# A change to a kernel

A Trainium2 kernel in raw Bass. Each change is traced through the code before it is run; then its result is given, and at the end why.

## The inputs

From the reference program:

~~~python
kernel_name = 'mk_vit_tower_d1_tok_img256_r4_7624f6'
~~~

The reference program's inputs, by name, type and shape:

~~~text
x: float32 [4, 64, 64, 64]
L0_tok_conv1_w: float32 [16, 64]
L0_tok_conv1_b: float32 [16]
L0_tok_bn_gamma: float32 [16]
L0_tok_bn_beta: float32 [16]
L0_tok_bn_mean: float32 [16]
L0_tok_bn_var: float32 [16]
L0_tok_conv2_w: float32 [9, 16]
L0_tok_conv2_b: float32 [9]
L0_attn_Wq: float32 [64, 64]
L0_attn_bq: float32 [64]
L0_attn_Wk: float32 [64, 64]
L0_attn_bk: float32 [64]
L0_attn_Wv: float32 [64, 64]
L0_attn_bv: float32 [64]
L0_attn_Wo: float32 [64, 64]
L0_attn_bo: float32 [64]
L0_ffn_gate_w: float32 [64, 8]
L0_ffn_gate_b: float32 [8]
L0_ffn_w1: float32 [8, 64, 256]
L0_ffn_b1: float32 [8, 256]
L0_ffn_w2: float32 [8, 256, 64]
L0_ffn_b2: float32 [8, 64]
~~~

## The kernel

This version passes the check below. Parts that the changes do not touch are left out, as marked.

~~~python
from contextlib import ExitStack
import numpy as np
import concourse.bass as bass
from concourse import mybir
F32 = mybir.dt.float32
F32R = mybir.dt.float32r
F16 = mybir.dt.float16
I32 = mybir.dt.int32
ALU = mybir.AluOpType
ACT = mybir.ActivationFunctionType
AX = mybir.AxisListType
P = 128
LN_EPS = 1e-5
BN_EPS = 1e-5
class Order:
    def __init__(self, eng, sem, base):
        self.eng, self.sem, self.base, self.n = eng, sem, base, 0
    def did(self, ins):
        ins.then_inc(self.sem, 1)
        self.n += 1
        return self.n
    def need(self, n):
        self.eng.wait_ge(self.sem, self.base + n)
    def then(self, ins):
        self.need(self.did(ins))
def tower(nc, x, conv1_w, conv1_b, bn_gamma, bn_beta, bn_mean, bn_var, conv2_w, conv2_b,
          Wq, bq, Wk, bk, Wv, bv, Wo, bo, gate_w, gate_b, w1, b1, w2, b2, out, slots_x):
    B, C, HH, WW = x.shape
    CR = conv1_w.shape[0]
    TAPS = conv2_w.shape[0]
    D = WW
    S = C * HH
    N = S // P
    RH = HH // 2
    E = gate_w.shape[1]
    F = w1.shape[2]
    CAP = -(-5 * B * S // (4 * E))
    GQ = 512
    G = S // GQ
    QT = GQ // P
    KC = S // 512
    STEPS = N // 2
    SCALE = float(D) ** -0.5
    LIFT = 8.0 * float(np.log(2.0)) / SCALE
    assert (B, C, HH, WW, CR, TAPS, E, F) == (4, 64, 64, 64, 16, 9, 8, 256)
    HALF = RH * WW
    PCH = HALF // 512
    FC = F // P
    CH = CAP // 512
    assert CH * 512 == CAP
    CENTER_FIRST = [4, 0, 1, 2, 3, 5, 6, 7, 8]
    FR = 20
    NOBODY = float(2 ** 20)
    LAG = 3
    MASK = LAG + 1
    PLAIN = ["", "", "", "aaa", "aaa", "aa", "a", "aaa", "aaa", "aa", "aaa", "aa", "aaa", "aaa", "aa", "aa", ""]
    RING = {
        "plain": PLAIN, "norm": PLAIN, "root": PLAIN, "last": [""] * 17,
        "taps": ["", "tt", "tt", "tt", "taa", "aaa", "ta", "aaa", "taa", "aaa", "aaa", "aaa", "aaa", "aaa", "aaa", "aaa", ""],
        "keys": ["", "", "k", "", "aaak", "aaa", "ak", "aaa", "aa", "k", "aaak", "aaa", "aak", "aaa", "ak", "aaa", "akaaaa"],
        "logits": ["", "", "", "", "aaal", "aaal", "aaal", "aaal", "aaal", "aaal", "aaal", "aaal", "aaa", "aaa", "aa", "", "c"],
    }
    BANK = {
# ... lines 64 to 69 left out
    RP = 4
    R32 = 4
    XR = CH
    BANK["norm"] = BANK["root"] = BANK["plain"]
    with ExitStack() as ctx:
        ctx.enter_context(nc.allow_non_contiguous_dma(reason="small weights, loaded once"))
        def sb(name, shape, dt=F32):
            return ctx.enter_context(nc.sbuf_tensor(name, shape, dt))
        def psum(name, shape):
            return ctx.enter_context(nc.psum_tensor(name, shape, F32))
        def sem(name):
            return ctx.enter_context(nc.semaphore(name))
# ... lines 82 to 85 left out
        ps_m = psum("ps_m", [P, 512])
        ident = sb("ident", [P, P])
        before = sb("before", [P, P])
# ... lines 89 to 95 left out
        wg = sb("wg", [P, D + 2])
# ... lines 97 to 116 left out
        y32 = sb("y32", [P, 512])
        tmp = sb("tmp", [P, 2, 8, WW])
# ... lines 119 to 133 left out
        live_q = sb("live_q", [65, GQ])
        live = sb("live", [65, 2, GQ])
# ... lines 136 to 140 left out
        oT = sb("oT", [P, GQ])
# ... lines 142 to 181 left out
        y_ready = sem("y_ready")
        s_tap = sem("s_tap")
# ... lines 184 to 202 left out
        a_used = sem("a_used")
        max_ready = sem("max_ready")
        mrow_full = sem("mrow_full")
        mrow_ready = sem("mrow_ready")
        s_full = sem("s_full")
        ph_ready = sem("ph_ready")
        pl_ready = sem("pl_ready")
        av_done = sem("av_done")
        oT_ready = sem("oT_ready")
        live_in = sem("live_in")
        post_full = sem("post_full")
        s_dve2 = sem("s_dve2")
        h_ready = sem("h_ready")
        lg_centred = sem("lg_centred")
        lg_exp = sem("lg_exp")
        s_dve3 = sem("s_dve3")
# ... lines 219 to 244 left out
        def wait_apart(eng, semaphore, value):
            eng.wait_ge(semaphore, value)
            eng.sem_inc(waits[eng.engine], 1)
        TAP_ENTRIES = PCH * TAPS
        KEY_ENTRIES = KC + QT * KC
        START = TAP_ENTRIES + KEY_ENTRIES
        count = {kind: len("".join(RING[kind])) for kind in RING}
        ROUND = 4 * count["taps"] + count["norm"] + count["root"] + count["keys"] + count["logits"]
# ... lines 253 to 280 left out
        def entries(kind, j):
            before_j = "".join(RING[kind][:j])
            for i, what in enumerate(RING[kind][j]):
                seen = before_j + RING[kind][j][:i]
                yield len(seen), what, seen.count(what)
        FILLS = E * CAP // (FR * P)
        N_CONST = 10 + 4 * 8 + 2 + 5
        ND1 = TAPS
# ... lines 289 to 291 left out
        ROUNDS = B + 1
# ... lines 293 to 320 left out
            def load_x(b):
                for half in range(2):
                    lo = 0 if half == 0 else RH - 1
                    sp.dma_start(
                        xh[half:P:2, 1 - half:RH + 2 - half, :],
                        x[bass.ds(b, 1), :, lo:lo + RH + 1, :].rearrange("a c r w -> (a c) r w")).then_inc(x_in, 16)
                    sp.dma_start(
                        xc[C * half:C * (half + 1), :],
                        x[bass.ds(b, 1), :, RH * half:RH * (half + 1), :].rearrange("a c r w -> (a c) (r w)"),
                    ).then_inc(x_in, 16)
            def store_h(b):
                wait_apart(sp, h_ready, G * (b + 1))
                sp.dma_start(out[bass.ds(b, 1)].rearrange("a (p n) d -> p (a n) d", p=P),
                             h[:, bass.ds(b % 2 * N, N), :]).then_inc(stored, 16)
                wait_apart(sp, stored, (b + 1) * 16)
                sp.sem_inc(h_free, 1)
# ... lines 337 to 366 left out
        def _(pool):
# ... lines 368 to 390 left out
            def put(at, rows):
                pool.indirect_dma_start(slots_x, bass.IndirectOffsetOnAxis(ap=at, axis=0),
                                        rows, None, bounds_check=E * CAP - 1,
                                        oob_is_err=False).then_inc(put_done, 16)
            PUT_AT = (1, 2, 4, 6, 8, 10, 12, 13)
# ... lines 396 to 412 left out
            def finish(base):
                wait_apart(pool, put_ready, B + 1)
                for n in range(N):
                    put(put_at[:, n:n + 1], xw[:, n, :])
# ... lines 417 to 432 left out
        def _(pe):
# ... lines 434 to 440 left out
            def q_product(t, g):
                for part in range(2):
                    mm = pe.matmul(ps_m[:], wq_p[:, part, :], xT[:, bass.ds(g * GQ, GQ)], start=(part == 0),
                                   stop=(part == 1))
                mm.then_inc(q_full, 1)
            def ring_free(base, p):
                if p >= 2:
                    pe.wait_ge(a_used, base + p - 1)
            def a_product(base, p, par, a):
                ring_free(base, p)
                qt, kc = a % QT, a // QT
                pe.matmul(ps_a[:, p % 2, :], q1[:, par, qt * P:(qt + 1) * P], kh[:, kc * 512:(kc + 1) * 512],
                          start=True, stop=True).then_inc(a_full, 1)
            def tap_product(base, p, par, k):
                ring_free(base, p)
                for part in range(2):
                    mm = pe.matmul(ps_a[:, p % 2, :], tapw[:, part, CENTER_FIRST[k], :, :], y[:, par, :],
                                   start=(part == 0), stop=(part == 1))
                mm.then_inc(a_full, 1)
            def k_product(base, p, im, c):
                ring_free(base, p)
                pe.wait_ge(xt_ready, KC * im + c + 1)
                for part in range(2):
                    mm = pe.matmul(ps_a[:, p % 2, :], wk_p[:, part, :], xT[:, c * 512:(c + 1) * 512],
                                   start=(part == 0), stop=(part == 1))
                mm.then_inc(a_full, 1)
            def logits_product(base, p, im, c):
                ring_free(base, p)
                pe.wait_ge(x2_ready, KC * im + c + 1)
                for n in range(4):
                    mm = pe.matmul(ps_a[:, p % 2, n * 2 * E:(n + 1) * 2 * E], y[:, c % 2, n * P:(n + 1) * P], gw_p[:],
                                   start=True, stop=True)
                mm.then_inc(a_full, 1)
            def count_product(base, p, im):
                ring_free(base, p)
                pe.wait_ge(cp_ready, im + 1)
                pe.matmul(ps_a[:, p % 2, 0:E], before[:], cum[:, 1, N - 1, :], start=True, stop=False)
                pe.matmul(ps_a[:, p % 2, 0:E], ones[:], carry[:], start=False, stop=True).then_inc(a_full, 1)
            def conv_product(im, i):
                pe.wait_ge(x_in, 64 * (im + 1))
                pe.matmul(ps_m[:], w1bd[:], xc[:, bass.ds(i * 512, 512)], start=True, stop=True).then_inc(conv1, 1)
            def transposed(c, full):
                for n in range(4):
                    mm = pe.transpose(ps_m[:, n * P:(n + 1) * P],
                                      xhl[:, 4 * c + n, :, :].rearrange("p t d -> p (t d)"), ident[:])
                mm.then_inc(full, 1)
            def max_rows(t):
                pe.wait_ge(max_ready, t + 1)
                pe.matmul(ps_m[D:D + QT, 0:P], rowmax[:], ident[:], start=True, stop=True).then_inc(mrow_full, 1)
            def start():
                pe.wait_ge(s_dset, 10)
                conv_product(0, 0)
                for i in range(PCH):
                    pe.wait_ge(y_ready, i + 1)
                    if i + 1 < PCH:
                        conv_product(0, i + 1)
                    for k in range(TAPS):
                        tap_product(0, i * TAPS + k, i % 2, k)
                pe.wait_ge(xn_ready, 1)
                transposed(0, xt_full)
                pe.wait_ge(xt_ready, 1)
                q_product(0, 0)
                pe.wait_ge(q_ready, 1)
                for c in range(KC):
                    if c >= 1:
                        pe.wait_ge(xt_ready, c + 1)
                    if c + 1 < KC:
                        transposed(c + 1, xt_full)
                    p = TAP_ENTRIES + c * (QT + 1)
                    k_product(0, p, 0, c)
                    pe.wait_ge(kh_ready, c + 1)
                    for i in range(QT):
                        a_product(0, p + 1 + i, 0, c * QT + i)
                max_rows(0)
            def weigh(t0, j, part, im=None):
                src, ready = ((ph, ph_ready), (pl, pl_ready))[part]
                if im is not None and j % 4 == 0 and part == 0:
                    pe.wait_ge(xs_ready, 4 * im + j // 4 + 1)
                pe.wait_ge(ready, t0 + j + 1)
                for i in range(2):
                    mm = pe.matmul(ps_o[:], xs[:, 2 * j + i, :], src[:, j % RP, i * 512:(i + 1) * 512],
                                   start=(j == 0 and i == 0 and part == 0), stop=(j == STEPS - 1 and i == 1 and part == 1))
                if part:
                    mm.then_inc(av_done, 1)
            def project(t):
                pe.wait_ge(live_in, t + 1)
                for qt in range(QT):
                    mm = pe.matmul(ps_m[:, qt * (D + 2):(qt + 1) * (D + 2)], oT[:, qt * P:(qt + 1) * P], wg[:],
                                   start=True, stop=True)
                mm.then_inc(post_full, 1)
            def bank(im, g, kind, j, before_it):
                what = BANK[kind][j]
                t = im * G + g
                if what == "conv":
                    pe.wait_ge(mrow_ready, t + 1)
                    conv_product(im + 1, g - 1)
                    return
                if before_it is None:
                    wait_apart(pe, mrow_ready, t + 1)
                elif before_it == "conv":
                    pe.wait_ge(y_ready, PCH * (im + 1) + g)
                elif before_it == "q":
                    wait_apart(pe, q_ready, t + 2)
                elif before_it == "post":
                    wait_apart(pe, h_ready, t)
                elif kind == "keys":
                    wait_apart(pe, xt_ready, KC * (im + 1) + int(before_it[1]) + 1)
                else:
                    wait_apart(pe, x2_ready, KC * (im - 1) + int(before_it[1]) + 1)
                if what == "q":
                    if kind == "keys":
                        pe.wait_ge(xt_ready, KC * (im + 1) + 1)
                    q_product(t + 1, 0 if kind == "keys" else g + 1)
                elif what == "post":
                    project(t - 1)
                elif kind == "keys":
                    if what == "T0":
                        wait_apart(pe, xn_ready, im + 2)
                    transposed(int(what[1]), xt_full)
                else:
                    if what in ("T0", "T6"):
                        wait_apart(pe, x2_split, 2 * (im - 1) + 1 + (what == "T6"))
                    transposed(int(what[1]), x2_full)
            def ring(im, g, par, kind, base, p, what, n):
                nxt = im + 1 if kind == "keys" else im
                if what == "a":
                    if n == 0:
                        pe.wait_ge(q_ready, im * G + g + 2)
                    if kind == "keys" and n % QT == 0:
                        pe.wait_ge(kh_ready, KC * nxt + n // QT + 1)
                    a_product(base, p, 1 - par, n)
                elif what == "t":
                    if n == 0:
                        pe.wait_ge(y_ready, PCH * (im + 1) + g)
                    tap_product(base, p, 1 - par, n)
                elif what == "k":
                    k_product(base, p, nxt, n)
                elif what == "l":
                    logits_product(base, p, im - 1, n)
                else:
                    count_product(base, p, im - 1)
            def group(im, g, par, kind, base, more):
                t0 = (im * G + g) * STEPS
                first = isinstance(g, int) and g == 0
                last_bank = None
                if -1 in BANK[kind]:
                    bank(im, g, kind, -1, None)
                    last_bank = BANK[kind][-1]
                for j in range(STEPS):
                    if j >= LAG:
                        lagged = (t0, j - LAG)
                    else:
                        lagged = None if first else (t0 - STEPS, STEPS - LAG + j)
                    pe.wait_ge(ph_ready, t0 + j - 1) if j >= 2 or not (first and kind == "plain") else None
                    if j == 0:
                        pe.wait_ge(mrow_ready, im * G + g + 1)
                    here = list(entries(kind, j))
                    for i in range(4):
                        if i < 2:
# ... lines 600 to 603 left out
                            if i == 1:
                                mm.then_inc(s_full, 1)
                        elif lagged is not None:
                            if j == LAG and i == 2 and not first:
                                pe.wait_ge(oT_ready, im * G + g)
                            weigh(*lagged, i - 2, im if first else None)
                        if i == 1 and j in BANK[kind] and not (BANK[kind][j] == "post" and kind == "plain" and first):
                            bank(im, g, kind, j, last_bank)
                            last_bank = BANK[kind][j]
                        if i < len(here):
                            p, what, n = here[i]
                            ring(im, g, par, kind, base, p, what, n)
                if kind == "keys":
                    for i, (p, what, n) in enumerate(entries(kind, STEPS)):
# ... lines 618 to 623 left out
                    for p, what, n in entries(kind, STEPS):
                        ring(im, g, par, kind, base, p, what, n)
            def finish(base):
                t0 = (B * G - 1) * STEPS
                for i in range(2 * LAG):
                    weigh(t0, STEPS - LAG + i // 2, i % 2)
                project(B * G - 1)
                for c in range(KC):
                    if c == 0:
                        pe.wait_ge(h_ready, B * G)
                        pe.wait_ge(x2_split, 2 * B - 1)
                    else:
                        pe.wait_ge(x2_ready, KC * (B - 1) + c)
                    if c == 6:
                        pe.wait_ge(x2_split, 2 * B)
                    transposed(c, x2_full)
                    if c >= 1:
                        logits_product(base, c - 1, B - 1, c - 1)
                logits_product(base, KC - 1, B - 1, KC - 1)
                count_product(base, KC, B - 1)
            stream(pe, start, group, finish)
            with pe.Fori(0, E // 2) as pair:
                def turn_in(c):
                    k = pair * (2 * CH) + c
                    wait_apart(pe, xmhl_ready, k + 1)
                    for i in range(4):
                        mm = pe.transpose(ps_a[:, c % 2, i * P:(i + 1) * P],
                                          xmhl[:, i, :, :].rearrange("p t d -> p (t d)"), ident[:])
                    mm.then_inc(xmT_full, 1)
                def hidden(c):
                    k = pair * (2 * CH) + c
                    if c % CH == 0:
                        pe.wait_ge(w_ready, pair * 2 + c // CH + 1)
                    pe.wait_ge(xmT_ready, k + 1)
                    for f in range(FC):
                        for part in range(2):
                            mm = pe.matmul(ps_s[:, 2 * (c % 2) + f, :], w1p[:, c // CH, part, f * P:(f + 1) * P],
                                           xmT[:, c % 2, :], start=(part == 0), stop=(part == 1))
                        mm.then_inc(hid_full, 1)
                def result(c):
                    k = pair * (2 * CH) + c
                    pe.wait_ge(hid_a, k + 1)
                    pe.wait_ge(hid_b, k + 1)
                    for f in range(FC):
                        mm = pe.matmul(ps_o[0:D, :], w2s[:, c // CH, f, :], hid[:, c % 2, f, :],
                                       start=(f == 0), stop=(f == 1))
                    mm.then_inc(yT_full, 1)
                def turn_out(c):
                    k = pair * (2 * CH) + c
                    wait_apart(pe, yT_ready, k + 1)
                    wait_apart(pe, ym_read, k + XR)
                    for i in range(4):
                        mm = pe.transpose(ps_m[:, i * D:(i + 1) * D], yT[c % 2][:, i * P:(i + 1) * P], ident[0:D, 0:D])
                    mm.then_inc(ym_full, 1)
                turn_in(0)
                for c in range(2 * CH):
# ... lines 680 to 687 left out
        def _(act):
# ... lines 689 to 694 left out
            def relu(im, i, par):
                act.wait_ge(conv1, PCH * im + i + 1)
                act.activation(y[:, par, :], ps_m[:], ACT.Relu,
                               bias=bn_bias[:], scale=bn_scale[:]).then_inc(y_high, 1)
            def root(nth, a, b):
                act.wait_ge(var_ready, nth + 1)
                act.activation(sd[:, a:b], var[:, a:b], ACT.Sqrt).then_inc(sd_ready, 1)
            def take_xT(im, c):
                act.wait_ge(xt_full, im * KC + c + 1)
                act.activation(xT[:, c * 512:(c + 1) * 512], ps_m[:], ACT.Copy).then_inc(xt_ready, 1)
            def take_x2(im, c, base, places):
                if c >= 2:
                    wait_apart(act, a_full, base + places[c - 2] + 1)
                act.wait_ge(x2_full, im * KC + c + 1)
                act.activation(y[:, c % 2, :], ps_m[:], ACT.Copy).then_inc(x2_ready, 1)
            def take_k(im, base, p, c):
                act.wait_ge(a_full, base + p + 1)
                act.activation(kh[:, c * 512:(c + 1) * 512], ps_a[:, p % 2, :], ACT.Identity,
                               bias=bk2[:]).then_inc(kh_ready, 1)
            def take_q(t, par):
                act.wait_ge(q_full, t + 1)
                act.activation(q2[0:D, par, :], ps_m[0:D, :], ACT.Identity, bias=bq2[0:D, :])
                act.activation(q1[:, par, :], ps_m[:], ACT.Identity, bias=bq2[:]).then_inc(qh_ready, 1)
            def take_o(t):
                act.wait_ge(av_done, (t + 1) * STEPS)
                act.activation(oT[:], ps_o[:], ACT.Copy).then_inc(oT_ready, 1)
            def exp_logits(im):
                act.wait_ge(lg_centred, im + 1)
                act.activation(lg_e, lg[:], ACT.Exp).then_inc(lg_exp, 1)
            def start():
                act.wait_ge(s_dset, 9)
                for i in range(PCH):
                    relu(0, i, i % 2)
                root(0, 0, N)
                take_xT(0, 0)
                take_q(0, 0)
                for c in range(KC):
                    if c + 1 < KC:
                        take_xT(0, c + 1)
                    take_k(0, 0, TAP_ENTRIES + c * (QT + 1), c)
            def bank(im, g, par, kind, j, base):
                what = BANK[kind][j]
                if what == "conv":
                    relu(im + 1, g - 1, 1 - par)
                elif what == "q":
                    take_q(im * G + g + 1, 1 - par)
                elif what != "post" and kind == "keys":
                    take_xT(im + 1, int(what[1]))
                elif what != "post":
                    take_x2(im - 1, int(what[1]), base,
                            [p for jj in range(STEPS) for p, w, _ in entries(kind, jj) if w == "l"])
# ... lines 746 to 777 left out
            def finish(base):
                take_o(B * G - 1)
                root(2 * B, N + 24, 2 * N)
                for c in range(KC):
                    take_x2(B - 1, c, base, list(range(KC)))
                exp_logits(B - 1)
            stream(act, start, group, finish)
            with act.Fori(0, E // 2) as pair:
                def take_xm(c):
                    act.wait_ge(xmT_full, pair * (2 * CH) + c + 1)
                    act.activation(xmT[:, c % 2, :], ps_a[:, c % 2, :], ACT.Copy).then_inc(xmT_ready, 1)
# ... lines 789 to 802 left out
        def _(dve):
# ... lines 804 to 850 left out
            dve.scalar_tensor_tensor(out=bn_bias[:], in0=bn_t[:, 3:4], scalar=bn_scale[:], in1=bn_raw[:, 2:3],
                                     op0=ALU.mult, op1=ALU.add).then_inc(s_dset, 1)
            dve.wait_ge(s_pset, 2)
            dve.tensor_copy(wg[:, 0:D], ps_m[:, 256:256 + D]).then_inc(s_dset, 1)
            dve.sem_inc(h_free, 1)
            def spread(v, n0, n1):
                return v.unsqueeze(2).to_broadcast([P, n1 - n0, D])
            def ln_place(which, n0, n1):
                return (xcen[:, n0:n1, :], xw[:, n0:n1, 0:D])[which]
            def ln_mean(order, im, which, n0, n1):
                src = h[:, bass.ds(im % 2 * N + n0, n1 - n0), :]
                order.then(dve.tensor_reduce(ln_s[:, which, 0, n0:n1], src, AX.X, ALU.add))
                order.then(dve.tensor_scalar(ln_s[:, which, 1, n0:n1], ln_s[:, which, 0, n0:n1], 1.0 / D, None, ALU.mult))
            def ln_centre(order, im, which, n0, n1):
                src = h[:, bass.ds(im % 2 * N + n0, n1 - n0), :]
                order.then(dve.tensor_tensor(ln_place(which, n0, n1), src, spread(ln_s[:, which, 1, n0:n1], n0, n1), ALU.subtract))
            def ln_squares(order, which, n0, n1):
                v = ln_place(which, n0, n1)
                if which == 0:
                    scratch = xhl[:, n0:n1, 0, :]
                else:
                    scratch = tmp[:].rearrange("p a r w -> p (a r) w")[:, 0:n1 - n0, :]
                order.then(dve.tensor_tensor(scratch, v, v, ALU.mult))
                order.then(dve.tensor_reduce(ln_q[:, which, n0:n1], scratch, AX.X, ALU.add))
                order.then(dve.tensor_scalar(var[:, which * N + n0:which * N + n1], ln_q[:, which, n0:n1], 1.0 / D, LN_EPS,
                                             ALU.mult, ALU.add))
            def ln_scale(order, which, n0, n1):
                v = ln_place(which, n0, n1)
                order.then(dve.reciprocal(ln_s[:, which, 2, n0:n1], sd[:, which * N + n0:which * N + n1]))
                order.then(dve.tensor_tensor(v, v, spread(ln_s[:, which, 2, n0:n1], n0, n1), ALU.mult))
            def ln_high(order, which, n0, n1):
                order.then(dve.tensor_copy(xhl[:, n0:n1, 0, :].bitcast(F32R), ln_place(which, n0, n1)))
            def ln_low(which, n0, n1, ready):
                dve.tensor_tensor(xhl[:, n0:n1, 1, :].bitcast(F32R), ln_place(which, n0, n1), xhl[:, n0:n1, 0, :],
                                  ALU.subtract).then_inc(ready, 1)
            ND_LN1, ND_LN2 = 9, 24
            def ln1(im, at):
                return Order(dve, s_ln1, im * ND_LN1 + at)
            def ln2(im, at):
                return Order(dve, s_ln2, im * ND_LN2 + at)
            def cast_xs(im, i):
                quarter = slice(8 * i, 8 * i + 8)
                order = Order(dve, s_cast, im * 4 + i)
                order.then(dve.tensor_copy(xs[:, quarter, 0:63], xcen[:, quarter, 0:63]))
                dve.tensor_tensor(xs[:, quarter, 65:128], xcen[:, quarter, 0:63], xs[:, quarter, 0:63],
                                  ALU.subtract).then_inc(xs_ready, 1)
            def low_y(im, i, par):
                dve.wait_ge(y_high, PCH * im + i + 1)
                order = Order(dve, s_tap, (im * PCH + i) * ND1)
                order.then(dve.tensor_scalar(y32[D:P, :], ps_m[D:P, :], bn_scale[D:P, :], bn_bias[D:P, :],
                                             ALU.mult, ALU.add))
                dve.scalar_tensor_tensor(out=y[D:P, par, :], in0=y32[D:P, :], scalar=0.0,
                                         in1=y[D:P, par, :].bitcast(F32),
                                         op0=ALU.max, op1=ALU.subtract).then_inc(y_ready, 1)
            def tap(im, i, base, p, kk):
                order = Order(dve, s_tap, (im * PCH + i) * ND1 + 1 + max(kk - 1, 0))
                mine = h[:, bass.ds(im % 2 * N + i * 8, 8), :]
                k = CENTER_FIRST[kk]
                dr, dc = k // 3, k % 3 - 1
                w0, w1_ = max(0, -dc), min(WW, WW - dc)
                wd = ps_a[:, p % 2, :].rearrange("p (r w) -> p r w", w=WW)[:, :, w0:w1_]
                src = xh[:, bass.ds(i * 8 + dr, 8), w0 + dc:w1_ + dc]
                if kk == 0:
                    dve.wait_ge(x_in, 64 * (im + 1))
                dve.wait_ge(a_full, base + p + 1)
                if kk == 0:
                    dve.tensor_tensor(mine, wd, src, ALU.mult).then_inc(a_used, 1)
                else:
                    dve.tensor_tensor(tmp[:, kk % 2, :, w0:w1_], wd, src, ALU.mult).then_inc(a_used, 1)
                    dve.wait_ge(a_used, base + p + 1)
                    order.then(dve.tensor_tensor(mine[:, :, w0:w1_], mine[:, :, w0:w1_],
                                                 tmp[:, kk % 2, :, w0:w1_], ALU.add))
                if kk == TAPS - 1:
                    dve.sem_inc(x_free, 1)
            def low_k(im, base, p, c):
                dve.wait_ge(kh_ready, KC * im + c + 1)
                dve.scalar_tensor_tensor(out=kl[0:D, c * 512:(c + 1) * 512], in0=ps_a[0:D, p % 2, :],
                                         scalar=bk2[0:D, :], in1=kh[0:D, c * 512:(c + 1) * 512].bitcast(F32),
                                         op0=ALU.add, op1=ALU.subtract).then_inc(a_used, 1)
            def reduce_a(base, p, a):
                dve.wait_ge(a_full, base + p + 1)
                dve.tensor_reduce(mx[:, a % QT, a // QT:a // QT + 1], ps_a[:, p % 2, :], AX.X, ALU.max).then_inc(a_used, 1)
            def whole_max(t, used):
                dve.wait_ge(a_used, used)
                dve.tensor_reduce(rowmax[:], mx[:], AX.X, ALU.max).then_inc(max_ready, 1)
            def take_max(t, par):
                dve.wait_ge(mrow_full, t + 1)
                dve.scalar_tensor_tensor(
                    out=q2[D:D + QT, par, :].rearrange("p (q c) -> p q c", q=QT),
                    in0=ps_m[D:D + QT, 0:P].unsqueeze(1).to_broadcast([QT, QT, P]), scalar=LIFT,
                    in1=own[D:D + QT, :, :], op0=ALU.subtract, op1=ALU.mult).then_inc(mrow_ready, 1)
            def low_q(t, par):
                dve.wait_ge(qh_ready, t + 1)
                dve.scalar_tensor_tensor(out=q1[D:P, par, :], in0=ps_m[D:P, :], scalar=bq2[D:P, :],
                                         in1=q1[D:P, par, :].bitcast(F32), op0=ALU.add, op1=ALU.subtract)
                dve.tensor_scalar(live_q[D:D + 1, :], ps_m[D:D + 1, :], bq2[D:D + 1, :], 0.0,
                                  ALU.add, ALU.not_equal).then_inc(q_ready, 1)
            def new_live(t, g, par):
                dve.wait_ge(q_ready, t + 1)
                dve.scalar_tensor_tensor(out=live[D:D + 1, par, :], in0=kh[D:D + 1, bass.ds(g * GQ, GQ)].bitcast(F32), scalar=0.0,
                                         in1=live_q[D:D + 1, :], op0=ALU.not_equal, op1=ALU.mult)
            def mask_row(t, par):
                dve.wait_ge(oT_ready, t + 1)
                dve.tensor_copy(oT[D:D + 1, :], live[D:D + 1, par, :]).then_inc(live_in, 1)
                dve.wait_ge(live_in, t + 1)
            def residual(im, g):
                order = Order(dve, s_dve2, (im * G + g) * ND2)
                mine = h[:, bass.ds(im % 2 * N + g * QT, QT), :]
                dve.wait_ge(post_full, im * G + g + 1)
                got_o = ps_m[:, 0:QT * (D + 2)].rearrange("p (q d) -> p q d", d=D + 2)
                order.then(dve.reciprocal(post[:, 0, :], got_o[:, :, D:D + 1].rearrange("p q a -> p (q a)")))
                order.then(dve.tensor_tensor(post[:, 1, :], post[:, 0, :],
                                             got_o[:, :, D + 1:D + 2].rearrange("p q a -> p (q a)"), ALU.mult))
                order.then(dve.tensor_tensor(att[:], got_o[:, :, 0:D],
                                             post[:, 1, :].unsqueeze(2).to_broadcast([P, QT, D]), ALU.mult))
                order.then(dve.tensor_tensor(att[:], att[:], bo_all[:].unsqueeze(1).to_broadcast([P, QT, D]), ALU.add))
                dve.tensor_tensor(mine, mine, att[:], ALU.add).then_inc(h_ready, 1)
                assert order.n == ND2
                wait_apart(dve, h_ready, im * G + g + 1)
            def over_e(v):
                return v.unsqueeze(2).to_broadcast([P, N, E])
            def over_n(v):
                return v.unsqueeze(1).to_broadcast([P, N, E])
            def take_logits(base, p, c):
                wait_apart(dve, a_full, base + p + 1)
                dve.tensor_reduce(lg[:, 4 * c:4 * c + 4, :], ps_a[:, p % 2, 0:8 * E].rearrange("p (n t e) -> p n e t", e=E, t=2),
                                  AX.X, ALU.add).then_inc(a_used, 1)
            def choose(im, used):
                order = Order(dve, s_dve3, im * ND3)
                wait_apart(dve, a_used, used)
                order.then(dve.tensor_tensor(lg[:], lg[:], over_n(gb_all[:]), ALU.add))
                order.then(dve.tensor_reduce(rt[:, 0, :], lg[:], AX.X, ALU.max))
                order.then(dve.tensor_tensor(oneh[:], lg[:], over_e(rt[:, 0, :]), ALU.is_equal))
                order.then(dve.tensor_tensor(oneh[:], oneh[:], over_n(e_down[:]), ALU.mult))
                order.then(dve.tensor_reduce(rt[:, 1, :], oneh[:], AX.X, ALU.max))
                dve.tensor_tensor(lg[:], lg[:], over_e(rt[:, 0, :]), ALU.subtract).then_inc(lg_centred, 1)
                order.then(dve.tensor_tensor(oneh[:], oneh[:], over_e(rt[:, 1, :]), ALU.is_equal))
                order.then(dve.tensor_copy(cum[:, 0, :, :], oneh[:]))
                src = 0
                for s in (1, 2, 4, 8, 16):
                    order.did(dve.tensor_copy(cum[:, 1 - src, 0:s, :], cum[:, src, 0:s, :]))
                    ins = dve.tensor_tensor(cum[:, 1 - src, s:N, :], cum[:, src, s:N, :], cum[:, src, 0:N - s, :], ALU.add)
                    src = 1 - src
                    if s < 16:
                        order.then(ins)
                    else:
                        ins.then_inc(cp_ready, 1)
                assert order.n == 16, order.n
            def places(im, base, p):
                order = Order(dve, s_dve3, im * ND3 + 16)
                wts = xw[:, :, D:D + 1].rearrange("p n a -> p (n a)")
                numbers = xw[:, :, D + 1:D + 2].rearrange("p n a -> p (n a)")
                wait_apart(dve, lg_exp, im + 1)
                order.then(dve.tensor_reduce(rt[:, 2, :], lg_e, AX.X, ALU.add))
                order.did(dve.reciprocal(rt[:, 3, :], rt[:, 2, :]))
                dve.wait_ge(a_full, base + p + 1)
                order.did(dve.tensor_tensor(carry[:], carry[:], cum[:, 1, N - 1, :], ALU.add))
                dve.tensor_copy(cbase[:], ps_a[:, p % 2, 0:E]).then_inc(a_used, 1)
                dve.wait_ge(a_used, base + p + 1)
                order.then(dve.tensor_tensor(cum[:, 0, :, :], cum[:, 1, :, :], over_n(cbase[:]), ALU.add))
                order.then(dve.tensor_tensor(cum[:, 0, :, :], cum[:, 0, :, :], oneh[:], ALU.mult))
                order.did(dve.tensor_reduce(rt[:, 4, :], cum[:, 0, :, :], AX.X, ALU.add))
                order.then(dve.tensor_tensor(oneh[:], oneh[:], over_n(e_base[:]), ALU.mult))
                order.then(dve.tensor_reduce(rt[:, 5, :], oneh[:], AX.X, ALU.add))
                order.then(dve.tensor_scalar(rt[:, 0, :], rt[:, 4, :], float(CAP), None, ALU.is_le))
                order.did(dve.tensor_tensor(wts, rt[:, 3, :], rt[:, 0, :], ALU.mult))
                order.did(dve.tensor_scalar(rt[:, 1, :], rt[:, 0, :], -4.0 * E * CAP, 4.0 * E * CAP, ALU.mult, ALU.add))
                order.did(dve.tensor_copy(numbers, token[:]))
                order.then(dve.tensor_scalar(rt[:, 2, :], rt[:, 4, :], -1.0, None, ALU.add))
                order.then(dve.tensor_tensor(rt[:, 2, :], rt[:, 2, :], rt[:, 5, :], ALU.add))
                order.did(dve.tensor_scalar(token[:], token[:], float(S), None, ALU.add))
                dve.tensor_tensor(put_at[:], rt[:, 2, :], rt[:, 1, :], ALU.add).then_inc(put_ready, 1)
                assert order.n == ND3 - 16, order.n
            def start():
                for i in range(PCH):
                    low_y(0, i, i % 2)
                    for kk in range(TAPS):
                        tap(0, i, 0, i * TAPS + kk, kk)
                dve.wait_ge(zero_out, 16 * FILLS)
                o = ln1(0, 0)
                ln_mean(o, 0, 0, 0, N)
                ln_centre(o, 0, 0, 0, N)
                ln_squares(o, 0, 0, N)
                dve.sem_inc(var_ready, 1)
                dve.wait_ge(sd_ready, 1)
                ln_scale(o, 0, 0, N)
                ln_high(o, 0, 0, N)
                ln_low(0, 0, N, xn_ready)
                assert o.n == ND_LN1, o.n
                low_q(0, 0)
                for c in range(KC):
                    p = TAP_ENTRIES + c * (QT + 1)
                    low_k(0, 0, p, c)
                    if c == 0:
                        new_live(0, 0, 0)
                    for i in range(QT):
                        reduce_a(0, p + 1 + i, c * QT + i)
                whole_max(0, START)
                take_max(0, 0)
                for i in range(4):
                    cast_xs(0, i)
# ... lines 1052 to 1101 left out
            def rest_var(im):
                ln_mean(ln2(im, 15), im, 1, 24, N)
                ln_centre(ln2(im, 17), im, 1, 24, N)
                ln_squares(ln2(im, 18), 1, 24, N)
                dve.sem_inc(var_ready, 1)
            def rest_scale(im):
                dve.wait_ge(sd_ready, 2 * im + 3)
                o = ln2(im, 21)
                ln_scale(o, 1, 24, N)
                ln_high(o, 1, 24, N)
                ln_low(1, 24, N, x2_split)
                assert 21 + o.n == ND_LN2, o.n
            def group(im, g, par, kind, base, more):
# ... lines 1115 to 1118 left out
                post_at = [j for j in BANK[kind] if BANK[kind][j] == "post"][0]
                if kind == "logits":
                    residual(im - 1, G - 1)
                if kind == "taps":
                    dve.wait_ge(h_free, im + 1)
                    low_y(im + 1, g - 1, 1 - par)
                def ring(p, what, n):
                    if what == "a":
                        reduce_a(base, p, n)
                    elif what == "t":
                        tap(im + 1, g - 1, base, p, n)
                    elif what == "k":
                        low_k(im + 1, base, p, n)
                    elif what == "l":
                        take_logits(base, p, n)
                for j in range(STEPS):
                    between(im, g, par, kind, more, j)
                    if j == q_at:
                        low_q(t + 1, 1 - par)
                        if first:
                            new_live(t + 1, g + 1, 1 - par)
                    if j == MASK and not first:
                        mask_row(t - 1, 1 - par)
                        if kind != "last":
                            new_live(t + 1, 0 if kind == "keys" else g + 1, 1 - par)
                    if j == post_at and not first:
                        residual(im, g - 1)
                    for p, what, n in entries(kind, j):
                        ring(p, what, n)
                if kind == "keys":
                    for p, what, n in entries(kind, STEPS):
                        ring(p, what, n)
                    mask_row(t, par)
                if kind == "last":
                    return
                whole_max(t + 1, base + count[kind] - (kind == "logits"))
                take_max(t + 1, 1 - par)
                if kind == "keys":
                    dve.wait_ge(av_done, (t + 1) * STEPS)
                    cast_xs(im + 1, 3)
                if kind == "logits":
                    choose(im - 1, base + count[kind] - 1)
                    places(im - 1, base, count[kind] - 1)
            def finish(base):
                mask_row(B * G - 1, 1)
                residual(B - 1, G - 1)
                rest_var(B - 1)
                rest_scale(B - 1)
                for c in range(KC):
                    take_logits(base, c, c)
                choose(B - 1, base + KC)
                places(B - 1, base, KC)
            stream(dve, start, group, finish)
            with dve.Fori(0, E // 2) as pair:
                order = Order(dve, s_dve4, pair * ND4)
                def parts(c):
                    k = pair * (2 * CH) + c
                    wait_apart(dve, xm_in[c % XR], (pair * 2 + c // XR + 1) * 16)
                    if c >= 1:
                        wait_apart(dve, xmT_full, k)
                    order.then(dve.tensor_copy(xmhl[:, :, 0, :].bitcast(F32R), xm[:, c % XR, :, 0:D]))
                    dve.tensor_tensor(xmhl[:, :, 1, :].bitcast(F32R), xm[:, c % XR, :, 0:D], xmhl[:, :, 0, :],
                                      ALU.subtract).then_inc(xmhl_ready, 1)
                def to_add(c):
# ... lines 1183 to 1187 left out
                    dve.tensor_tensor(rows, ps_m[:, 0:4 * D].rearrange("p (a d) -> p a d", d=D),
                                      xm[:, c % XR, :, D:D + 1].to_broadcast([P, 4, D]), ALU.mult).then_inc(ym_read, 1)
                    dve.wait_ge(ym_read, k + 1 + XR)
                    order.then(dve.tensor_scalar(yscr, rows, 0.0, None, ALU.min))
# ... lines 1192 to 1197 left out
                for c in range(2 * CH):
# ... lines 1199 to 1207 left out
                    dve.tensor_scalar(hid[:, c % 2, 1, :], ps_s[:, 2 * (c % 2) + 1, :],
                                      b1c[:, bass.ds(e, 1), 1:2].rearrange("p a b -> p (a b)"), 0.0,
                                      ALU.add, ALU.max).then_inc(hid_b, 1)
                    if c + 1 < 2 * CH:
                        parts(c + 1)
# ... lines 1213 to 1216 left out
_INS = ['x', 'L0_tok_conv1_w', 'L0_tok_conv1_b', 'L0_tok_bn_gamma', 'L0_tok_bn_beta', 'L0_tok_bn_mean',
# ... lines 1218 to 1220 left out
def kernel(**inputs):
# ... lines 1222 to 1225 left out
    for name in _INS:
        a = np.ascontiguousarray(inputs[name])
        arrays[f"in_{name}"] = a
        args.append(nc.dram_tensor(f"in_{name}", a.shape, mybir.dt.from_np(a.dtype), kind="ExternalInput").ap())
    b, c, hh, ww = inputs['x'].shape
    slots = -(-5 * b * c * hh // 4)
    args.append(nc.dram_tensor("out_0", (b, c * hh, ww), F32, kind="ExternalOutput").ap())
    args.append(nc.dram_tensor("slots_x", (slots, ww + 2), F32).ap())
# ... lines 1234 to 1237 left out
~~~

## The check

Each version is built for the chip and then run in the instruction-level simulator with its race detector on. The run must end, and the outputs must be finite and agree with the reference within bounds. A version can fail by a data race, a semaphore race, a deadlock, NaN or inf, wrong values, a read of memory that it has not written, or a refusal by the build. The simulator fills memory that was never written with NaN and refuses most reads of bytes that still belong to an earlier tile.

## Change 1, to the kernel above

~~~diff
--- before.py
+++ after.py
@@ -52,7 +52,6 @@
     FR = 20
     NOBODY = float(2 ** 20)
     LAG = 3
-    MASK = LAG + 1
     PLAIN = ["", "", "", "aaa", "aaa", "aa", "a", "aaa", "aaa", "aa", "aaa", "aa", "aaa", "aaa", "aa", "aa", ""]
     RING = {
         "plain": PLAIN, "norm": PLAIN, "root": PLAIN, "last": [""] * 17,
@@ -209,7 +208,7 @@
         pl_ready = sem("pl_ready")
         av_done = sem("av_done")
         oT_ready = sem("oT_ready")
-        live_in = sem("live_in")
+        live_ready = sem("live_ready")
         post_full = sem("post_full")
         s_dve2 = sem("s_dve2")
         h_ready = sem("h_ready")
@@ -522,13 +521,13 @@
                                    start=(j == 0 and i == 0 and part == 0), stop=(j == STEPS - 1 and i == 1 and part == 1))
                 if part:
                     mm.then_inc(av_done, 1)
-            def project(t):
-                pe.wait_ge(live_in, t + 1)
+            def project(t, par):
                 for qt in range(QT):
-                    mm = pe.matmul(ps_m[:, qt * (D + 2):(qt + 1) * (D + 2)], oT[:, qt * P:(qt + 1) * P], wg[:],
-                                   start=True, stop=True)
+                    dst = ps_m[:, qt * (D + 2):(qt + 1) * (D + 2)]
+                    pe.matmul(dst, oT[:, qt * P:(qt + 1) * P], wg[:], start=True, stop=False)
+                    mm = pe.matmul(dst, live[D:D + 1, par, qt * P:(qt + 1) * P], wg[D:D + 1, :], start=False, stop=True)
                 mm.then_inc(post_full, 1)
-            def bank(im, g, kind, j, before_it):
+            def bank(im, g, par, kind, j, before_it):
                 what = BANK[kind][j]
                 t = im * G + g
                 if what == "conv":
@@ -552,7 +551,9 @@
                         pe.wait_ge(xt_ready, KC * (im + 1) + 1)
                     q_product(t + 1, 0 if kind == "keys" else g + 1)
                 elif what == "post":
-                    project(t - 1)
+                    wait_apart(pe, live_ready, t)
+                    wait_apart(pe, oT_ready, t)
+                    project(t - 1, 1 - par)
                 elif kind == "keys":
                     if what == "T0":
                         wait_apart(pe, xn_ready, im + 2)
@@ -584,7 +585,7 @@
                 first = isinstance(g, int) and g == 0
                 last_bank = None
                 if -1 in BANK[kind]:
-                    bank(im, g, kind, -1, None)
+                    bank(im, g, par, kind, -1, None)
                     last_bank = BANK[kind][-1]
                 for j in range(STEPS):
                     if j >= LAG:
@@ -608,7 +609,7 @@
                                 pe.wait_ge(oT_ready, im * G + g)
                             weigh(*lagged, i - 2, im if first else None)
                         if i == 1 and j in BANK[kind] and not (BANK[kind][j] == "post" and kind == "plain" and first):
-                            bank(im, g, kind, j, last_bank)
+                            bank(im, g, par, kind, j, last_bank)
                             last_bank = BANK[kind][j]
                         if i < len(here):
                             p, what, n = here[i]
@@ -627,7 +628,9 @@
                 t0 = (B * G - 1) * STEPS
                 for i in range(2 * LAG):
                     weigh(t0, STEPS - LAG + i // 2, i % 2)
-                project(B * G - 1)
+                pe.wait_ge(live_ready, B * G)
+                pe.wait_ge(oT_ready, B * G)
+                project(B * G - 1, 1)
                 for c in range(KC):
                     if c == 0:
                         pe.wait_ge(h_ready, B * G)
@@ -902,12 +905,15 @@
                 dve.scalar_tensor_tensor(out=y[D:P, par, :], in0=y32[D:P, :], scalar=0.0,
                                          in1=y[D:P, par, :].bitcast(F32),
                                          op0=ALU.max, op1=ALU.subtract).then_inc(y_ready, 1)
-            def tap(im, i, base, p, kk):
-                order = Order(dve, s_tap, (im * PCH + i) * ND1 + 1 + max(kk - 1, 0))
+            products = (tmp[:, 0, :, :], tmp[:, 1, :, :], y32[:].rearrange("p (r w) -> p r w", w=WW))
+            def tap_columns(kk):
+                dc = CENTER_FIRST[kk] % 3 - 1
+                return max(0, -dc), min(WW, WW - dc)
+            def tap(im, i, base, p, kk, entry_before=None):
                 mine = h[:, bass.ds(im % 2 * N + i * 8, 8), :]
                 k = CENTER_FIRST[kk]
                 dr, dc = k // 3, k % 3 - 1
-                w0, w1_ = max(0, -dc), min(WW, WW - dc)
+                w0, w1_ = tap_columns(kk)
                 wd = ps_a[:, p % 2, :].rearrange("p (r w) -> p r w", w=WW)[:, :, w0:w1_]
                 src = xh[:, bass.ds(i * 8 + dr, 8), w0 + dc:w1_ + dc]
                 if kk == 0:
@@ -916,12 +922,27 @@
                 if kk == 0:
                     dve.tensor_tensor(mine, wd, src, ALU.mult).then_inc(a_used, 1)
                 else:
-                    dve.tensor_tensor(tmp[:, kk % 2, :, w0:w1_], wd, src, ALU.mult).then_inc(a_used, 1)
-                    dve.wait_ge(a_used, base + p + 1)
-                    order.then(dve.tensor_tensor(mine[:, :, w0:w1_], mine[:, :, w0:w1_],
-                                                 tmp[:, kk % 2, :, w0:w1_], ALU.add))
+                    if kk == 2:
+                        dve.wait_ge(y_ready, PCH * im + i + 1)
+                    if kk >= 4:
+                        Order(dve, s_tap, (im * PCH + i) * ND1 + 1).need(kk - 3)
+                    dve.tensor_tensor(products[kk % 3][:, :, w0:w1_], wd, src, ALU.mult).then_inc(a_used, 1)
+                if kk >= 2:
+                    add_tap(im, i, kk - 1, entry_before)
                 if kk == TAPS - 1:
+                    add_tap(im, i, kk, base + p + 1)
+                    order = Order(dve, s_tap, (im * PCH + i) * ND1)
+                    order.need(ND1)
                     dve.sem_inc(x_free, 1)
+                return base + p + 1
+            def add_tap(im, i, kk, used):
+                w0, w1_ = tap_columns(kk)
+                mine = h[:, bass.ds(im % 2 * N + i * 8, 8), w0:w1_]
+                order = Order(dve, s_tap, (im * PCH + i) * ND1 + 1 + kk - 1)
+                dve.wait_ge(a_used, used)
+                if kk >= 2:
+                    order.need(0)
+                order.did(dve.tensor_tensor(mine, mine, products[kk % 3][:, :, w0:w1_], ALU.add))
             def low_k(im, base, p, c):
                 dve.wait_ge(kh_ready, KC * im + c + 1)
                 dve.scalar_tensor_tensor(out=kl[0:D, c * 512:(c + 1) * 512], in0=ps_a[0:D, p % 2, :],
@@ -948,11 +969,7 @@
             def new_live(t, g, par):
                 dve.wait_ge(q_ready, t + 1)
                 dve.scalar_tensor_tensor(out=live[D:D + 1, par, :], in0=kh[D:D + 1, bass.ds(g * GQ, GQ)].bitcast(F32), scalar=0.0,
-                                         in1=live_q[D:D + 1, :], op0=ALU.not_equal, op1=ALU.mult)
-            def mask_row(t, par):
-                dve.wait_ge(oT_ready, t + 1)
-                dve.tensor_copy(oT[D:D + 1, :], live[D:D + 1, par, :]).then_inc(live_in, 1)
-                dve.wait_ge(live_in, t + 1)
+                                         in1=live_q[D:D + 1, :], op0=ALU.not_equal, op1=ALU.mult).then_inc(live_ready, 1)
             def residual(im, g):
                 order = Order(dve, s_dve2, (im * G + g) * ND2)
                 mine = h[:, bass.ds(im % 2 * N + g * QT, QT), :]
@@ -1024,8 +1041,9 @@
             def start():
                 for i in range(PCH):
                     low_y(0, i, i % 2)
+                    entry = None
                     for kk in range(TAPS):
-                        tap(0, i, 0, i * TAPS + kk, kk)
+                        entry = tap(0, i, 0, i * TAPS + kk, kk, entry)
                 dve.wait_ge(zero_out, 16 * FILLS)
                 o = ln1(0, 0)
                 ln_mean(o, 0, 0, 0, N)
@@ -1122,11 +1140,12 @@
                 if kind == "taps":
                     dve.wait_ge(h_free, im + 1)
                     low_y(im + 1, g - 1, 1 - par)
+                tap_entry = [None]
                 def ring(p, what, n):
                     if what == "a":
                         reduce_a(base, p, n)
                     elif what == "t":
-                        tap(im + 1, g - 1, base, p, n)
+                        tap_entry[0] = tap(im + 1, g - 1, base, p, n, tap_entry[0])
                     elif what == "k":
                         low_k(im + 1, base, p, n)
                     elif what == "l":
@@ -1137,18 +1156,15 @@
                         low_q(t + 1, 1 - par)
                         if first:
                             new_live(t + 1, g + 1, 1 - par)
-                    if j == MASK and not first:
-                        mask_row(t - 1, 1 - par)
+                    if j == post_at and not first:
+                        residual(im, g - 1)
                         if kind != "last":
                             new_live(t + 1, 0 if kind == "keys" else g + 1, 1 - par)
-                    if j == post_at and not first:
-                        residual(im, g - 1)
                     for p, what, n in entries(kind, j):
                         ring(p, what, n)
                 if kind == "keys":
                     for p, what, n in entries(kind, STEPS):
                         ring(p, what, n)
-                    mask_row(t, par)
                 if kind == "last":
                     return
                 whole_max(t + 1, base + count[kind] - (kind == "logits"))
@@ -1160,7 +1176,6 @@
                     choose(im - 1, base + count[kind] - 1)
                     places(im - 1, base, count[kind] - 1)
             def finish(base):
-                mask_row(B * G - 1, 1)
                 residual(B - 1, G - 1)
                 rest_var(B - 1)
                 rest_scale(B - 1)
~~~

### Trace

1. Hunks in order.
   - `MASK` goes.
   - `live_in` becomes `live_ready`.
   - `project` gains `par`. Each of its four slices of bank `ps_m` becomes an `oT` product plus a one-row product from `live[D:D+1]` and `wg[D:D+1]`.
   - `bank` gains `par` and waits on `live_ready` and `oT_ready`. PE's `finish` does the same.
   - `tap` delays each add by one tap and rotates three buffers: `tmp[0]`, `tmp[1]` and `y32`. `add_tap` is new, on `s_tap`.
   - `new_live` increments `live_ready`, and `mask_row` goes.
   - DVE's `group` moves `new_live` behind `residual`.
   - The `keys` and `finish` calls of `mask_row` go.

2. Tap buffers. `products[kk % 3]` gives kk=1 tmp[1], 2 y32, 3 tmp[0], 4 tmp[1], 5 y32, 8 y32. Does kk=4 overwrite tmp[1] before the add of kk=1 has read it? `need(kk - 3)` waits for s_tap ≥ base+1+1. The base block holds one `low_y` count plus add 1, so that add is complete. At kk=8, `need(5)` waits for adds 1 to 5, and y32's last reader was add 5. For kk=2, y32 still feeds `low_y`'s second instruction; `dve.wait_ge(y_ready, PCH * im + i + 1)` closes that.

3. Add order. `add_tap(kk)` has base 9·block+kk. For kk=2, `need(0)` waits for 9·block+2, which is `low_y` plus add 1. For kk=8 it waits for 8, which is `low_y` plus seven adds. The count then ends at 9, equal to ND1=TAPS. The product read is guarded by `entry_before`, the previous tap's `base + p + 1` on `a_used`. Add 1 runs inside tap 2 with tap 1's value, which also covers tap 0's write of `mine`. The last tap passes its own `base + p + 1`.

4. Ends of a tap block. `order.need(ND1)` before `x_free` completes all adds. So the next `low_y` may write y32, tap 3 may write tmp[0], and `ln_mean` may read `h`. The `taps` ring holds 2+2+2+1+1+1 = 9 t entries, and `tap_entry` is rebuilt per group. Could the delayed add stall PE? `a_used` is raised by the product itself, before the add, so the ring slot frees no later than before. Shapes agree: y32 viewed as 8×64 has the same sliced columns.

5. The added matmul. `live` and `wg` are both F32, both start at partition 64 with K=1, and the output is [128, 66] in `ps_m`. Four slices end at column 264, inside the 512-column bank. Opening slice qt+1 with `start=True` clears the bank's bits, but slice qt has already received both products, and the Trainium skill's PSUM page says matmuls complete in program order and only bits are cleared. The K=1 tile shares row group 64 with the K=128 product; the row-tile warning concerns different row tiles running concurrently, and a full-height tile occupies that row group itself. `live` row 64 is written by `new_live` before any read.

6. Values. Formerly `oT` row 64 was overwritten by the mask. Now row 64 keeps the sum over `xs` column 64, times `wg` row 64, and the mask is added to it. `cast_xs` writes columns 0:63 and 65:128, so column 64 keeps its set-up value. That set-up is in the lines left out. A zero gives the old result exactly; a one would add the denominator to the mask column. The printed lines do not decide; a column left blank between the high and low halves is consistent with zero.

7. Counts of `live_ready`. `start` gives 1, and each of the 31 groups other than `last` gives one, so the total is 32 = B·G. `project(t-1)` needs `new_live(t-1)`, the t-th increment, issued in group t-2: wait value t fits. `finish` waits for 32, which is reachable.

8. Reuse of `live`. `new_live(t+1)` writes slot 1-par, the same slot `project(t-1)` reads. In a non-first group it now follows `residual(im, g - 1)`, which waits for `post_full` ≥ t, raised by the last live matmul. In `logits`, `residual(im - 1, G - 1)` precedes the loop. Both close the overwrite.

9. Deadlock by the move. `new_live(t+1)` waits for `q_ready` t+2, from `low_q` at `q_at`. The earlier code reached it at j=4, so q_at ≤ 4. It also needed `mask_row` before `residual`, so post_at ≥ 4. Order holds. In `keys`, the first k entry is at j=2, so chunk 0 of `kh` is ready.

10. Waits lost with `mask_row`. In `keys`, the `oT_ready` wait goes, but `dve.wait_ge(av_done, (t + 1) * STEPS)` still guards `cast_xs`. `bank` now waits for `oT_ready` itself. Earlier readers of `ps_m` are covered by the `before_it` waits.

11. PE's `finish`. Formerly `live_in` ≥ 32 came after DVE's `residual(B-1, G-2)` had read `ps_m`. Now `live_ready` 32 is raised a group earlier. Can `project(31)` overwrite `ps_m` under that read? `oT_ready` 32 needs the last `weigh` steps, hence `ph_ready` and `pl_ready` up to the end of the last group. An order exists if the chain behind those passes through DVE after `post_at`, by `between` or by ACT's square root waiting on `var_ready`. Those lines are left out. The layer norm of rows 0:24 must fall there, since `finish` handles only 24:N, and ACT must wait for it before later exponentials. The order is probable, not printed.

12. Weighing. The tap pipeline, counts and slot reuse close on printed lines. Two places remain on unseen lines: the value of `xs` column 64 and the order of `finish`'s `project` after the last `residual`. If a fault exists, the second, a data race on `ps_m`, is the likelier. The riskiest new access is `new_live`'s overwrite of the slot PE reads, closed by `dve.wait_ge(post_full, im * G + g + 1)`. The forecast is a pass, with moderate confidence.

Verdict before the run: it passes the check (chance of passing: 62 in 100).

### Result

The version failed with a data race.

~~~text
PsumBankConflict: PSUM bank conflict (core 0): PE WRITE(ps_m) and the earlier DVE READ(ps_m) both use PSUM bank 7, partitions 0-31, and nothing orders them: the earlier instruction is DVE instruction #2002 and engine PE is only synchronized with DVE instructions through #1999.
Prior Instruction I-11173 : DVE TensorTensor wait:S[s_dve2]>=122 out=[dt.float32@att_set:[[256, 128], [1, 256]]] in=[dt.float32@ps_m_set:[[512, 128], [66, 4], [1, 64]], dt.float32@post_set+4:[[8, 128], [1, 4], [0, 64]]] op=AluOpType.mult  update:S[s_dve2]++1
Current Instruction I-6126 :  PE Matmult wait:S[oT_ready]>=32 out=[dt.float32@ps_m_set:[[512, 128], [1, 66]]] in=[dt.float32@wg_set:[[66, 128], [1, 66]], dt.float32@oT_set:[[512, 128], [1, 128]]] start_tensor_calc=True stop_tensor_calc=False tile_size=(128, 128) tile_position=(0, 0) 
~~~

## Trying a fix

Step 11 found it: DVE #2002, waiting for `s_dve2` 122, is `residual(B-1, G-2)` (t=30, likely base 120), while PE, after `oT_ready` 32, reaches only #1999. PE's `finish` must wait for that residual's closing count, `h_ready` B·G-1 = 31, before `project` overwrites `ps_m`.

~~~diff
--- before.py
+++ after.py
@@ -629,4 +629,5 @@
                 for i in range(2 * LAG):
                     weigh(t0, STEPS - LAG + i // 2, i % 2)
+                pe.wait_ge(h_ready, B * G - 1)
                 pe.wait_ge(live_ready, B * G)
                 pe.wait_ge(oT_ready, B * G)
~~~

Count 31 of `h_ready` comes from the last instruction of `residual(B-1, G-2)`, behind its completed reads of `ps_m`. It cannot deadlock: that residual needs `post_full` 31, raised in the last group before PE's `finish`. Count 32 needs the `post_full` of the guarded `project`, so it follows the wait. Unproved remains the value of `xs` column 64, which could give wrong values only at the final comparison; a zero there is likely. Chance of passing: 87 in 100.

The patched version passed the check.

The run confirms that waiting for `h_ready` 31 before `project(B * G - 1, 1)` removes the race and does not deadlock, and the values agree; the patched version was not run on a chip. It cures the fault and keeps the whole change. PE's `finish` gives up only an overlap of its last `project` with residual 30. The race forbids that overlap for the three instructions that read `ps_m`; the last two do not touch the bank, and the old `live_in` wait covered them too. The value of `xs` column 64 was a guess at left-out lines; the value check raised nothing against it.

## Why change 1 failed

The deciding rule, from the message and the Trainium skill's PSUM page, is that PE and VectorE accesses to one bank and quadrant need ordering. Before the change, `project` waited for `live_in` ≥ 32, raised by `mask_row(B * G - 1, 1)` behind residual 30; `live_ready` reaches 32 before it. On a chip an overlap would raise `PSUM_COLLISION` or corrupt the read; whether the timing makes them meet is not run.

The trace in hindsight. Step 11 named the right pair and then let it go: "An order exists if the chain behind those passes through DVE after `post_at`", followed by "probable, not printed". It leaned on the layer norm of rows 0:24. With QT = 4 those rows are groups 0 to 5 of the image, so that work needs residuals only through index 29. Residual 30 writes rows 24 to 27, which `rest_var` handles in `finish`. The norm's data therefore do not require residual 30. Where `between` issues that work is not printed; the message settles that the order is missing.

Step 12 ranked this race as the likelier fault and still forecast a pass on the unseen order. It also called `new_live`'s overwrite the riskiest new access, though printed waits close that one; the riskiest was the write of `ps_m` in PE's `finish`. Step 10's "Earlier readers of `ps_m` are covered by the `before_it` waits" does not extend to `finish`, which calls `project` directly.

Step 6's other doubt, column 64 of `xs`, concerns lines that the patched version keeps, and it met the value check there.

To carry over. When a change replaces a semaphore with one raised earlier on the same engine, list which earlier accesses the old wait also covered, such as reads of a shared PSUM bank. Check that each one that conflicts with what follows the wait is still ordered, by a wait that remains or by a new one, above all in an epilogue call that bypasses the loop's waits.
